# A change to a kernel

A Trainium2 kernel in raw Bass. Each change is traced through the code before it is run; then its result is given, and at the end why.

## The inputs

The reference program's inputs, by name, type and shape:

~~~text
x: float32 [12500, 64]
src: int32 [200000]
dst: int32 [200000]
edge_type_4: int32 [200000]
edge_weight: float32 [200000]
L0_gnn_W1: float32 [64, 64]
L0_gnn_b1: float32 [64]
L0_gnn_W2: float32 [64, 64]
L0_gnn_b2: float32 [64]
L1_gnn_W: float32 [4, 64, 64]
L1_gnn_b: float32 [4, 64]
L1_gnn_w_ih: float32 [192, 64]
L1_gnn_w_hh: float32 [192, 64]
L1_gnn_b_ih: float32 [192]
L1_gnn_b_hh: float32 [192]
L2_gnn_W1: float32 [64, 64]
L2_gnn_b1: float32 [64]
L2_gnn_W2: float32 [64, 64]
L2_gnn_b2: float32 [64]
L3_gnn_W: float32 [64, 128]
L3_gnn_b: float32 [64]
L3_gnn_gamma: float32 [64]
L3_gnn_beta: float32 [64]
~~~

## The kernel

This version passes the check below. Parts that the changes do not touch are left out, as marked.

~~~python
import math
from contextlib import ExitStack
import concourse.bass as bass
from concourse import mybir
# ... lines 5 to 10 stand in the diff
P = 128
N = 12500
E = 200000
D = 64
TYPES = 4
STEPS = 4
# ... lines 17 to 19 left out
NB = -(-N // P)
NBX = NB + 2 * CH
NCH = NB // CH
ROWS = -(-E // P)
VISITS = ROWS - 1 + NB
VT = -(-VISITS // P)
GRP = 10
HALF = GRP // 2
PITCH = D + 1
BANK = 512
GROUPS = VISITS // GRP
SPAN = GROUPS // 2
SLOTS = SPAN + NCH
PEEL = 6
RING = 30
RING_ROWS = RING * GRP
# ... lines 36 to 42 left out
GIN, GATED, MIXED, CONV, LAST, EDGE = 0, (1, 2, 3), 4, 5, 6, 7
WRITES_SUMS = {GIN: 0, 1: 0, 2: 0, 3: 0, MIXED: 4, CONV: 1}
SUMS_AT = [1]
for _n in range(EDGE):
    SUMS_AT.append(SUMS_AT[-1] + GROUPS + (SLOTS if _n in WRITES_SUMS else 0))
STAT_CH = 14
STAT = -(-GROUPS // STAT_CH) * STAT_CH
# ... lines 50 to 54 left out
HOLD = 4
TINY = 1e-20
FAR = 1 << 20
assert (GROUPS - 6) % HOLD == 0
assert GROUPS * GRP == VISITS and 2 * SPAN == GROUPS and SPAN % 2 == 1 and SLOTS % 2 == 0
assert NCH * CH == NB and BATCHES % 2 == 1 and RING % 2 == 0
assert all((k * BY_GRP[0]) >> BY_GRP[1] == k // GRP for k in range(ROWS + NB + 2 * GRP))
assert all((k * BY_SPAN[0]) >> BY_SPAN[1] == k // (2 * GRP) for k in range(VISITS))
assert all((k * BY_RING[0]) >> BY_RING[1] == k // RING_ROWS for k in range(ROWS))
def gnn_kernel(nc, x, dst_rows, src_cols, type_cols, row_ends, batch_ends, L0_W1, L0_b1, L0_W2, L0_b2, L1_Wt, L1_b,
               L1_wih, L1_whh, L1_bih, L1_bhh, L2_W1, L2_b1, L2_W2, L2_b2, L3_Wt, L3_b, L3_gamma, L3_beta, out):
    def dram(name, shape, dt):
        return nc.dram_tensor(name, shape, dt).ap()
    tab_gin = dram("tab_gin", [P * NBX, D], F32)
    tab_gated = [dram(f"tab_gated{i}", [P * NBX * TYPES, D], F32) for i in range(2)]
    tab_gcn = [dram(f"tab_gcn{i}", [P * NBX, D], F32) for i in range(2)]
    tab_edge = dram("tab_edge", [P * NBX, D], F32)
    x_gin = dram("x_gin", [P, NBX, D], F32)
    x_last = dram("x_last", [P, NBX, D], F32)
# ... lines 74 to 79 stand in the diff
        def sem(name):
            return ctx.enter_context(nc.semaphore(name))
        def sems(*names):
            return [sem(n) for n in names]
        def cut(t, at, shape):
            names = "abcd"[:len(shape)]
            lens = dict(zip(names[1:], shape[1:]))
            return t[:, at:at + math.prod(shape)].rearrange(f"p ({' '.join(names)}) -> p {' '.join(names)}", **lens)
        ps = ctx.enter_context(nc.psum_tensor("ps", [P, 8 * BANK], F32))
        RINGF = sb("RINGF", [P, RING_ROWS * PITCH])
        A = sb("A", [P, NBX * P])
        DLOC = sb("DLOC", [P, VT * P])
        IDX = sb("IDX", [P, VT * P], I32)
        IDX4 = sb("IDX4", [P, VT * P], I32)
        LISTS = sb("LISTS", [P, GROUPS * LPG], I32)
        OH = sb("OH", [P, 2, GRP, P])
        TEMP = sb("TEMP", [P, 4736])
# ... lines 97 to 101 left out
        IDENT = sb("IDENT", [P, P])
# ... lines 103 to 119 left out
        DUE = sb("DUE", [P, 2])
# ... lines 121 to 126 left out
        WG = sb("WG", [P, 4 * D])
        BG = sb("BG", [1, 2, 4 * D])
# ... lines 129 to 145 left out
        FIRST, CHUNK, FREE, LASTS, APART = (MORE[:, at:at + n] for at, n in (
            (0, GROUPS), (CHUNK_AT, SLOTS), (FREE_AT, BATCHES), (LAST_AT, 2), (APART_AT, SLOTS // 2)))
        PICK = cut(TEMP, 0, [2, CH, P])
        XG = cut(TEMP, 512, [2, CH * P])
        XT = cut(TEMP[0:PITCH, :], 1024, [2, CH * P])
        R1 = cut(TEMP[0:PITCH, :], 1536, [2, CH * P])
        RZ = cut(TEMP, 2048, [2, CH, P])
        NN = cut(TEMP, 2560, [2, CH, D])
        NEXT = cut(TEMP, 2816, [2, CH, D])
        DZ = cut(TEMP, 3072, [CH, D])
        CEN = cut(TEMP, 3200, [2, CH, D])
        SQ = cut(TEMP, 3456, [CH, D])
        TW = cut(TEMP, 3584, [2, CH * TYPES * D])
        LN = cut(TEMP, 4608, [2, 4, CH])
        OHf = OH[:, :, :, :].rearrange("p a u e -> p (a u e)")
        BELOW = cut(TEMP, 0, [NB, VT])
        EB = OHf[:, 0:VT * P].bitcast(I32).rearrange("p (g e) -> p g e", g=VT)
        DL16 = OHf[:, VT * P:VT * P + VT * P // 2].bitcast(BF16).rearrange("p (g e) -> p g e", g=VT)
        DVIS = cut(TEMP, 0, [VT, P])
        LOW = RINGF[:, NB * D:NB * D + VT * P].bitcast(I32)
        BLK = TEMP[0:1, 0:VT * P].bitcast(I32)
        VROW = TEMP[0:1, VT * P:VT * P + VISITS].bitcast(I32).rearrange("a (g u) -> a g u", u=GRP)
        KTMP = OHf[0:1, 0:VISITS].bitcast(I32).rearrange("a (g u) -> a g u", u=GRP)
        MASK = IDX4[:, :].bitcast(F32)
        AT = SLOT1
        OTS = cut(TEMP, 0, [2, GRP, P])
        DROW = TEMP[:, 2 * GRP * P:3 * GRP * P].bitcast(BF16).rearrange("p (h u e) -> p h u e", h=2, u=GRP)
        TOTALS = cut(TEMP, 3 * GRP * P, [2, P])
        JOINED, SQUARED = (OHf[:, k * 2 * GRP * D:(k + 1) * 2 * GRP * D].rearrange(
            "p (h u f) -> p h u f", h=2, u=GRP) for k in range(2))
        LOADED, MOVED = (cut(RINGF, k * 2 * GRP * D, [2, GRP, D]) for k in range(2))
        ACTED, REST = (cut(RINGF, (1 + k) * 4 * GRP * D, [HOLD, GRP, D]) for k in range(2))
        LOW16 = RINGF[:, 12 * GRP * D:14 * GRP * D].bitcast(BF16).rearrange("p (k u f) -> p k u f", k=HOLD, u=GRP)
# ... lines 179 to 185 stand in the diff
        ps_g = places[:, :, :, 0:HALF * PITCH].rearrange("p h a (u f) -> p h a u f", u=HALF)
        ps_u = places[:, :, :, 0:HALF * D].rearrange("p h a (u f) -> p h a u f", u=HALF)
        ps_ramp = [bank(2 * h)[:, BANK - P:BANK] for h in range(2)]
        ps_t, ps_t2 = bank(4)[:, 0:CH * P], bank(4)[:, CH * P:]
        ps_gate = [bank(5 + k).rearrange("p (c f) -> p c f", c=CH) for k in range(2)]
        ps_hid = [bank(5 + k)[0:D, 0:CH * P] for k in range(2)]
# ... lines 192 to 199 left out
        ends_in, x_in, w_in, typ_in, more_in = sems("ends_in", "x_in", "w_in", "typ_in", "more_in")
        iota_done, vnum_set, dve_done, below, totals, rows_known, rows_in = sems(
            "iota_done", "vnum_set", "dve_done", "below", "totals", "rows_known", "rows_in")
        cols_done, turned, tabled, blk_out, blk_in, loc_set, dloc_cast, dloc_out, due_set, due_turned = sems(
            "cols_done", "turned", "tabled", "blk_out", "blk_in", "loc_set", "dloc_cast", "dloc_out", "due_set",
            "due_turned")
        centred, squared, varred, rooted, normed, idx_set, table_out = sems(
            "centred", "squared", "varred", "rooted", "normed", "idx_set", "table_out")
        pool_go, pe_go, dve_go, act_go = sems("pool_go", "pe_go", "dve_go", "act_go")
        weights_set, root_deg, more_clear, at_in = sems("weights_set", "root_deg", "more_clear", "at_in")
        rows_gated = sems("rows_gated0", "rows_gated1")
        rows_other = sems("rows_other0", "rows_other1")
        onehot = sems("onehot0", "onehot1")
        batch_in, ring_free, product, sums, table_ready = sems(
            "batch_in", "ring_free", "product", "sums", "table_ready")
        s_picked, s_turned, s_copied, s_gated = sems("s_picked", "s_turned", "s_copied", "s_gated")
        s_relu, s_hidden, s_sig, s_pre, s_tanh, s_mix = sems(
            "s_relu", "s_hidden", "s_sig", "s_pre", "s_tanh", "s_mix")
        s_xs, s_sum, s_cen, s_sq, s_root, s_rstd, s_feat = sems(
            "s_xs", "s_sum", "s_cen", "s_sq", "s_root", "s_rstd", "s_feat")
        s_turned2, s_copied2, s_made, s_typed, s_conv = sems(
            "s_turned2", "s_copied2", "s_made", "s_typed", "s_conv")
        sent = sems("sent0", "sent1")
# ... lines 223 to 234 stand in the diff
            return (rows_gated, n - 1) if 1 <= n <= STEPS else (rows_other, max(0, n - STEPS))
        def positions(eng, span, *stages):
            def stages_at(p, i, r, tail):
                for lag, stage in stages:
                    odd = (r - lag) % 2
                    if isinstance(p, int):
                        if 0 <= p - lag < SLOTS:
                            stage(p - lag, odd, (p - lag) // 2, tail)
                    else:
                        stage(p - lag, odd, i + (r - lag - odd) // 2, tail)
            for p in range(PEEL):
                span(p)
                stages_at(p, p // 2, p % 2, False)
            with eng.Fori(PEEL // 2, SPAN // 2) as i:
                for r in range(2):
                    span(2 * i + r)
                    stages_at(2 * i + r, i, r, False)
            span(SPAN - 1)
            stages_at(SPAN - 1, SPAN // 2, 0, False)
            stages_at(SPAN, SPAN // 2, 1, True)
            with eng.Fori(SPAN // 2 + 1, SLOTS // 2) as i:
                for r in range(2):
                    stages_at(2 * i + r, i, r, True)
            for p in range(SLOTS, SLOTS + max(lag for lag, _ in stages)):
                stages_at(p, p // 2, p % 2, True)
        def groups_apart(eng, body):
            for h in range(2):
                body(h, h, 0)
            with eng.Fori(1, SPAN) as i:
                for h in range(2):
                    body(2 * i + h, h, i)
        def groups_in_fours(body):
            def of(eng):
                for g in range(6):
                    body(g, g % 2, g % HOLD, g // 2)
                with eng.Fori(0, (GROUPS - 6) // HOLD) as j:
                    for r in range(HOLD):
                        body(HOLD * j + 6 + r, r % 2, (6 + r) % HOLD, 2 * j + 3 + r // 2)
            return of
        def later(v, least=1):
            return not isinstance(v, int) or v >= least
        def group_cols(t, g):
            return t[:, bass.ds(g * GRP, GRP)]
        def chunk_of(t, c):
            return t[:, bass.ds(c, CH), :]
        def by_block(table, width):
            return table.rearrange("(p b t) f -> p b (t f)", p=P, b=NBX, t=width // D)
        @block.sync
        def _(sp):
# ... lines 284 to 312 left out
            for n in range(EDGE):
# ... lines 314 to 317 left out
                def free(b):
                    groups = sp.value_load(FREE[:, bass.ds(b - RING, 1)], min_val=1, max_val=GROUPS)
                    sp.wait_ge(product, n * GROUPS + groups)
                    sp.sem_inc(ring_free, 1)
                with sp.Fori(0, RING // 2 - 1) as i:
                    for h in range(2):
                        come(h, i * GRP + GRP)
                with sp.Fori(RING // 2 - 1, ODD_BATCHES - 1) as i:
# ... lines 326 to 336 left out
                if n == GIN:
                    sp.dma_start(AT.rearrange("a (g u) -> a g u", u=LPG)[:, :, 0:GRP],
                                 blk_dram.rearrange("g (a e) -> a (g e)", a=1)[:, 0:VISITS].rearrange(
                                     "a (g u) -> a g u", u=GRP)).then_inc(at_in, 16)
            def load_row(g, h):
                sp.dma_start(DROW[:, h, :, :].rearrange("p u e -> p (u e)"),
                             dloc_dram[bass.ds(g * GRP, GRP), :].rearrange("u e -> (u e)").partition_broadcast(P)
                             ).then_inc(drow_in[h], 16)
            def keep(g, h):
                sp.wait_ge(e_joined, g + 1)
                sp.dma_start(kept[:, bass.ds(g * GRP, GRP), :], JOINED[:, h, :, :]).then_inc(kept_out[h], 16)
            def load_and_keep(g, h):
# ... lines 349 to 354 stand in the diff
                load_row(h, h)
            with sp.Fori(1, SPAN) as i:
                for h in range(2):
                    load_and_keep(2 * i + h, h)
            for h in range(2):
                keep(GROUPS - 2 + h, h)
            for h in range(2):
                sp.wait_ge(kept_out[h], 16)
# ... lines 363 to 376 stand in the diff
                             ).then_inc(stored, 16)
            sp.wait_ge(stored, 32)
        @block.gpsimd
        def _(pool):
            kw = dict(allow_small_or_imprecise_dtypes=True)
            nc.gpsimd.iota(IOTAR[:, :], [[1, P]], base=0, channel_multiplier=0, **kw).then_inc(iota_done, 1)
            nc.gpsimd.iota(VIS[:, :], [[P, VT]], base=0, channel_multiplier=1, **kw).then_inc(iota_done, 1)
            nc.gpsimd.iota(BND[:, :], [[P, NB]], base=P, channel_multiplier=0, **kw).then_inc(iota_done, 1)
            nc.gpsimd.iota(IOB[:, :], [[1, NB]], base=1, channel_multiplier=0, **kw).then_inc(iota_done, 1)
            nc.gpsimd.iota(VROW, [[GRP, GROUPS], [1, GRP]], base=0, channel_multiplier=0).then_inc(vnum_set, 1)
            nc.gpsimd.iota(TWICE[:, :], [[CH, NCH]], base=-CH * NCH, channel_multiplier=0, **kw).then_inc(vnum_set, 1)
            nc.gpsimd.iota(TURN[:, :], [[1, NCH]], base=0, channel_multiplier=0).then_inc(vnum_set, 1)
            nc.gpsimd.iota(LASTROW[:, :], [[GRP, BATCHES]], base=GRP - 1, channel_multiplier=0).then_inc(vnum_set, 1)
            pool.wait_ge(rows_known, 1)
            for g in range(VT):
                nc.gpsimd.indirect_dma_start(
                    out=EB[:, g, :], out_offset=None, in_=dst_rows,
                    in_offset=bass.IndirectOffsetOnAxis(ap=TJ[:, g:g + 1], axis=0)).then_inc(rows_in, 16)
            def gather(n, table, index, pitch):
                rows, turn = rows_of(n)
                for b in range(BATCHES):
# ... lines 398 to 404 left out
                    elif b >= RING:
                        pool.wait_ge(e_joined, min(b - RING + REACH, GROUPS))
                        pool.sem_inc(pool_go, 1)
                    for k in range(b * GRP, min((b + 1) * GRP, ROWS)):
                        at = (k % RING_ROWS) * pitch
                        nc.gpsimd.indirect_dma_start(
                            out=RINGF[:, at:at + D], out_offset=None, in_=table,
                            in_offset=bass.IndirectOffsetOnAxis(ap=index[:, k:k + 1], axis=0)
# ... lines 413 to 423 left out
            pool.wait_ge(table_ready, 2 * CONV)
            gather(CONV, tab_gcn[0], IDX, D)
            pool.wait_ge(table_ready, 2 * LAST)
            gather(LAST, tab_gcn[1], IDX, D)
            pool.wait_ge(table_ready, 2 * EDGE)
            gather(EDGE, tab_edge, IDX, D)
            def low(g, k):
                pool.wait_ge(e_rest, g + 1)
                nc.gpsimd.tensor_tensor(LOW16[:, k, :, :], REST[:, k, :, :], MID16[:, k, :, :], ALU.subtract
                                        ).then_inc(e_low, 1)
            def split(g, h, k, i):
                pool.wait_ge(e_acted, g + 1)
                nc.gpsimd.tensor_tensor(REST[:, k, :, :], ACTED[:, k, :, :], HIGH16[:, k, :, :], ALU.subtract
                                        ).then_inc(e_rest, 1)
                if later(g):
                    low(g - 1, (k + 3) % HOLD)
            groups_in_fours(split)(pool)
            low(GROUPS - 1, (GROUPS - 1) % HOLD)
        @block.scalar
        def _(act):
            act.wait_ge(centred, 1)
            nc.scalar.activation(SUMS, H[:, :, :], ACT.Square).then_inc(squared, 1)
            nc.scalar.copy(FEAT, X0).then_inc(x_held, 1)
# ... lines 447 to 450 left out
            nc.scalar.copy(DL16, DVIS).then_inc(dloc_cast, 1)
            act.wait_ge(turned, 1)
            nc.scalar.copy(DLOC[:, :], ps[:, 0:VT * P]).then_inc(tabled, 1)
            act.wait_ge(turned, 2)
            nc.scalar.copy(BT[:, :], bank(4)[0:VT, 0:P]).then_inc(tabled, 1)
            act.wait_ge(loc_set, 1)
            def no_groups(p):
                pass
            def copied(n, rows):
                def stage(s, odd, i, tail):
                    act.wait_ge(s_turned, n * SLOTS + s + 1)
                    if later(s, 2) or n:
                        act.wait_ge(s_gated, n * SLOTS + s - 1)
                    nc.scalar.copy(XG[0:rows, odd, :], ps_t[0:rows, :]).then_inc(s_copied, 1)
                return stage
            def copied2(n, func):
                def stage(s, odd, i, tail):
                    act.wait_ge(s_turned2, n * SLOTS + s + 1)
                    if later(s, 2) or n:
                        act.wait_ge(s_made, n * SLOTS + s - 1)
                    nc.scalar.activation(XT[0:D, odd, :], ps_t2[0:D, :], func).then_inc(s_copied2, 1)
                return stage
            def hidden(s, odd, i, tail):
                act.wait_ge(s_gated, s + 1)
                if later(s, 2):
                    act.wait_ge(s_hidden, s - 1)
                nc.scalar.activation(R1[0:D, odd, :], ps_hid[odd], ACT.Relu, bias=B01[:, 0:1]).then_inc(s_relu, 1)
# ... lines 478 to 496 left out
            def fetch(s, odd, i, tail):
                c = act.value_load(CHUNK[:, bass.ds(s, 1)], min_val=0, max_val=NB + CH)
                if later(s, 2):
                    act.wait_ge(s_xs, SLOTS + s - 1)
                nc.scalar.dma_start(XIN[:, odd, :, :], chunk_of(x_gin, c)).then_inc(x_come[odd], 16)
            def store(table, turn):
                def stage(s, odd, i, tail):
                    c = act.value_load(CHUNK[:, bass.ds(s, 1)], min_val=0, max_val=NB + CH)
# ... lines 505 to 507 left out
            def send(n, table, width, done, turn):
                def stage(s, odd, i, tail):
                    c = act.value_load(CHUNK[:, bass.ds(s, 1)], min_val=0, max_val=NB + CH)
                    act.wait_ge(done, turn * SLOTS + s + 1)
                    nc.scalar.dma_start(chunk_of(by_block(table, width), c),
                                        TW[:, odd, 0:CH * width].rearrange("p (c f) -> p c f", c=CH)
                                        ).then_inc(sent[odd], 16)
                return stage
            def typed(n):
                def stage(s, odd, i, tail):
                    act.wait_ge(s_made, n * SLOTS + s + 1)
                    if later(s, 2) or n:
                        act.wait_ge(sent[odd], n * (8 * SLOTS) + i * 16)
                    nc.scalar.copy(TW[:, odd, :], bank(7)).then_inc(s_typed, 1)
                return stage
            positions(act, no_groups, (1, hidden), (0, copied(GIN, D)), (4, typed(GIN)),
                      (4, send(GIN, tab_gated[1], TYPES * D, s_typed, GIN)), (3, copied2(GIN, ACT.Copy)), (2, root(0)),
                      (2, store(x_gin, 0)))
            act.wait_ge(sums, SUMS_AT[1])
            nc.scalar.activation(SB[:, :], CNT[:, :], ACT.Sqrt, bias=ONES[:, 0:1]).then_inc(root_deg, 1)
            for n in GATED:
                positions(act, no_groups, (1, gates(n)), (0, copied(n, P)), (1, bent(n)), (3, typed(n)),
                          (3, send(n, tab_gated[(n + 1) % 2], TYPES * D, s_typed, n)), (2, copied2(n, ACT.Copy)))
            for h in range(2):
                act.wait_ge(x_out[h], SLOTS // 2 * 16)
# ... lines 533 to 539 stand in the diff
                act.wait_ge(e_joined, g + 1)
                nc.scalar.activation(SQUARED[:, h, :, :], JOINED[:, h, :, :], ACT.Square).then_inc(e_squared, 1)
            for h in range(2):
                square(h, h)
            with act.Fori(1, SPAN) as i:
                for h in range(2):
# ... lines 546 to 549 left out
        def _(pe):
# ... lines 551 to 553 left out
            for k in range(2):
                ins = nc.tensor.matmul(bank(5)[0:1, k * P:(k + 1) * P], DUE[:, k:k + 1], IDENT[:, :], start=True,
                                       stop=True)
            ins.then_inc(due_turned, 1)
            pe.wait_ge(cols_done, 1)
            for g in range(VT):
                ins = nc.tensor.transpose(ps[:, g * P:(g + 1) * P], DVIS[:, g, :], IDENT[:, :])
            ins.then_inc(turned, 1)
            nc.tensor.transpose(bank(4)[0:VT, 0:P], BJ128[:, :], IDENT[:, :]).then_inc(turned, 1)
            def load_many(table, g, most):
                values = []
                for q in range(QUADS):
                    _, regs = nc.values_load_multi_w_load_instructions(
                        table[:, bass.ds(g * LPG + 4 * q, 4)], engines=[mybir.EngineType.PE], min_val=0,
                        max_val=most, skip_runtime_bounds_check_because="at most ten blocks in a group")
                    values += list(regs)
                return values[:GRP]
            def zero(base):
                for k in range(2):
                    nc.tensor.matmul(ps[:, base + k * BANK:base + k * BANK + HALF * PITCH], ZERO[:, 0:P],
                                     ZERO[:, 0:HALF * PITCH], start=True, stop=True)
            def accumulate(base, place, width, onehots_, rows_):
                return nc.tensor.matmul(ps[:, base:][:, bass.ds(place, width)], onehots_, rows_, start=False,
                                        stop=False, skip_group_check=True)
            def products(n, width, slots, pitch):
                def group(p, h):
                    g, base = 2 * p + h, 2 * BANK * h
                    at = load_many(LOC, g, BANK + (HALF - 1) * PITCH)
                    rows = load_many(slots, g, (RING_ROWS - 1) * pitch)
                    needed = pe.value_load(LOC[:, bass.ds(g * LPG + GRP, 1)], min_val=1, max_val=BATCHES)
                    pe.wait_ge(onehot[h], n * SPAN + p + 1)
                    pe.sem_inc(pe_go, 1)
                    zero(base)
                    pe.wait_ge(batch_in, n * BATCHES + needed)
                    for u in range(GRP):
                        ins = accumulate(base, at[u], width, OH[:, h, u, :], RINGF[:, bass.ds(rows[u], width)])
                    ins.then_inc(product, 1)
# ... lines 591 to 594 left out
            def turn(n, width, lag):
                def stage(s, odd, i, tail):
                    pe.wait_ge(s_picked, n * SLOTS + s + 1)
                    pe.sem_inc(pe_go, 1)
                    if later(s) or n:
                        pe.wait_ge(s_copied, n * SLOTS + s)
                        pe.sem_inc(pe_go, 1)
                    if later(s, lag + 1) or n:
                        pe.wait_ge(s_copied2, n * SLOTS + (max(0, s - lag) if isinstance(s, int) else s - lag))
                        pe.sem_inc(pe_go, 1)
                    for k in range(CH):
                        ins = nc.tensor.transpose(ps_t[0:width, k * P:(k + 1) * P], PICK[:, odd, k, 0:width],
                                                  IDENT[:, :])
                    ins.then_inc(s_turned, 1)
                return stage
            def turn2(n, lag=None):
                def stage(s, odd, i, tail):
                    pe.wait_ge(s_feat, n * SLOTS + s + 1)
                    pe.sem_inc(pe_go, 1)
                    if later(s) or n:
                        pe.wait_ge(s_copied2, n * SLOTS + s)
                        pe.sem_inc(pe_go, 1)
                    if lag is not None:
                        turns = min(s + lag + 1, SLOTS) if isinstance(s, int) else s + lag + 1
                        pe.wait_ge(s_copied, n * SLOTS + turns)
                        pe.sem_inc(pe_go, 1)
                    for k in range(CH):
                        ins = nc.tensor.transpose(ps_t2[0:D, k * P:(k + 1) * P], NEXT[:, odd, k, :], IDENT[:, :])
                    ins.then_inc(s_turned2, 1)
                return stage
            def hidden(s, odd, i, tail):
                pe.wait_ge(s_copied, s + 1)
                pe.sem_inc(pe_go, 1)
                if later(s, 2):
                    pe.wait_ge(s_xs, s - 1)
                    pe.sem_inc(pe_go, 1)
                nc.tensor.matmul(ps_hid[odd], W01[:, :], XG[0:D, odd, :], start=True, stop=True).then_inc(s_gated, 1)
            def mlp_out(s, odd, i, tail):
                pe.wait_ge(s_relu, s + 1)
                pe.sem_inc(pe_go, 1)
                for k in range(CH):
                    ins = nc.tensor.matmul(ps_x[odd][:, k, :], R1[:, odd, k * P:(k + 1) * P], W02[:, :], start=True,
                                           stop=True)
                ins.then_inc(s_hidden, 1)
            def gates(n):
                def stage(s, odd, i, tail):
                    pe.wait_ge(s_copied, n * SLOTS + s + 1)
                    pe.sem_inc(pe_go, 1)
# ... lines 643 to 646 left out
                    pe.sem_inc(pe_go, 1)
                    nc.tensor.matmul(bank(5 + odd), ONE16[:, :], BG3[:, :], start=True, stop=True)
                    for k in range(CH):
                        ins = nc.tensor.matmul(ps_gate[odd][:, k, :], XG[:, odd, k * P:(k + 1) * P], WG[:, :],
                                               start=False, stop=False, skip_group_check=True)
                    ins.then_inc(s_gated, 1)
                return stage
            def make(n, out_, rows, weights, done, turn_):
                def stage(s, odd, i, tail):
                    pe.wait_ge(s_copied2, n * SLOTS + s + 1)
                    pe.sem_inc(pe_go, 1)
                    if later(s) or turn_:
                        pe.wait_ge(done, turn_ * SLOTS + s)
                        pe.sem_inc(pe_go, 1)
                    for k in range(CH):
                        ins = nc.tensor.matmul(out_[:, k, :], XT[0:rows, odd, k * P:(k + 1) * P], weights,
                                               start=True, stop=True)
                    ins.then_inc(s_made, 1)
# ... lines 665 to 671 left out
            for n in GATED:
                positions(pe, products(n, D, SLOT, D), (1, gates(n)), (0, turn(n, P, 2)),
                          (3, make(n, ps_type, PITCH, WT[:, :], s_typed, n)), (2, turn2(n, 2)))
            positions(pe, products(MIXED, D, SLOT, D), (1, gates(MIXED)), (0, turn(MIXED, P, 3)),
                      (4, make(MIXED, ps_conv, D, W2[:, 0, :], s_conv, 0)), (3, turn2(MIXED, 3)))
            positions(pe, products(CONV, D, SLOT, D), (1, make(CONV, ps_conv, D, W2[:, 1, :], s_conv, 1)),
                      (0, turn2(CONV)))
            positions(pe, products(LAST, D, SLOT, D),
                      (2, make(LAST, ps_vu, D, W3[:, :, :].rearrange("p a f -> p (a f)"), s_conv, 2)),
                      (1, turn2(LAST)))
# ... lines 682 to 685 left out
            def pick_u(g, h):
                at = load_many(AT, g, (NB - 1) * P)
                pe.wait_ge(e_turned, g + 1)
                if later(g, 2):
                    pe.wait_ge(e_joined, g - 1)
                for u in range(GRP):
                    ins = nc.tensor.matmul(ps_u[:, h, u // HALF, u % HALF, :], OTS[:, h, u, :],
                                           Af[:, D:][:, bass.ds(at[u], D)], start=True, stop=True)
                ins.then_inc(e_picked, 1)
            def total_group(g, h):
                if not isinstance(g, int) or g < GROUPS - 1:
                    pick_u(g + 1, 1 - h)
                pe.wait_ge(e_squared, g + 1)
                for w, table in enumerate((JOINED, SQUARED)):
                    for u in range(0, GRP, 2):
                        ins = nc.tensor.matmul(ps_stat[w][:, bass.ds(2 * g, 2)],
                                               table[:, h, u:u + 2, :].rearrange("p u f -> p (u f)"),
                                               MASK[:, bass.ds(g * GRP + u, 2)], start=False, stop=False,
                                               skip_group_check=True)
                ins.then_inc(e_counted, 1)
            pick_u(0, 0)
            total_group(0, 0)
            with pe.Fori(0, SPAN - 1) as i:
                total_group(2 * i + 1, 1)
                total_group(2 * i + 2, 0)
            total_group(GROUPS - 1, 1)
            pe.wait_ge(stat_wide, 1)
            for w in range(2):
                for u in range(2):
                    ins = nc.tensor.matmul(ps[:, w * D:(w + 1) * D], TOTALS[:, w, :], IDENT[:, u * D:(u + 1) * D],
                                           start=u == 0, stop=u == 1)
            ins.then_inc(stat_sum, 1)
            pe.wait_ge(e_moved, 1)
# ... lines 719 to 731 stand in the diff
        def _(dve):
            count = [0]
            def link(ins):
                count[0] += 1
                ins.then_inc(dve_done, 1)
                dve.wait_ge(dve_done, count[0])
# ... lines 738 to 751 left out
            V.tensor_scalar(IDENT[:, :], IOTAR[:, :], VIS[:, 0:1], None, ALU.is_equal)
            dve.wait_ge(ends_in, 16)
            link(V.tensor_copy(ENDF[:, :], ENDS[:, :]))
            link(V.tensor_tensor(BELOW[:, :, :], ENDF[:, :].unsqueeze(1).broadcast_to([P, NB, VT]),
                                 BND[:, :].unsqueeze(2).broadcast_to([P, NB, VT]), ALU.is_lt))
# ... lines 757 to 765 left out
            def over_f(t):
                return t[:, 0:NB].unsqueeze(2).broadcast_to([P, NB, D])
# ... lines 768 to 783 left out
            for g in range(VT):
                ins = V.tensor_scalar(DVIS[:, g, :], EB[:, g, :], BJ128[:, g:g + 1], None, ALU.subtract)
            ins.then_inc(cols_done, 1)
# ... lines 787 to 850 left out
            total, rest = BG[:, 0, :], BG[:, 1, :]
            link(V.tensor_tensor(total, total, rest, ALU.add))
            for part in range(3):
                one = BG3[32 * part:32 * part + 1, :].rearrange("a (k f) -> a k f", k=CH)
                link(V.tensor_copy(one, total.unsqueeze(1).broadcast_to([1, CH, 4 * D])))
                if part < 2:
                    link(V.tensor_copy(rest, one[:, 0, :]))
                    link(V.tensor_tensor(total, total, rest, ALU.subtract))
# ... lines 859 to 867 left out
            for h in range(2):
                V.tensor_copy(ps_ramp[h], IOTAR[:, :])
# ... lines 870 to 873 left out
            def onehots(g, h):
                cols = group_cols(DLOC, g)
                return V.tensor_tensor(OH[:, h, :, :], ps_ramp[h].unsqueeze(1).broadcast_to([P, GRP, P]),
                                       cols.unsqueeze(2).broadcast_to([P, GRP, P]), ALU.is_equal)
            def window(g):
                b = dve.value_load(FIRST[:, bass.ds(g, 1)], min_val=0, max_val=NB - GRP)
                return (A3[:, bass.ds(b, GRP), 0:D].rearrange("p (a u) f -> p a u f", a=2),
                        CNT[:, bass.ds(b, GRP)].rearrange("p (a u) -> p a u", a=2))
# ... lines 882 to 886 left out
            def summed(n, p, tail):
                return SUMS_AT[n] + (GROUPS if tail else 2 * p + 2) + written_before(n, p)
            def sum_edges(n):
                def span(p):
                    for h in range(2):
                        g = 2 * p + h
                        into, counts = window(g)
                        dve.wait_ge(product, n * GROUPS + g + 1)
                        dve.sem_inc(dve_go, 1)
                        dve.wait_ge(sums, summed(n, p, False) - 2 + h)
                        ins = V.tensor_tensor(into, into, ps_g[:, h, :, :, 0:D], ALU.add)
                        if n == GIN:
# ... lines 899 to 905 stand in the diff
            def chunk(s):
                return dve.value_load(CHUNK[:, bass.ds(s, 1)], min_val=0, max_val=NB + CH)
            def sums_of(c):
                return chunk_of(A3, c)[:, :, 0:D]
            def feat_of(c):
                return chunk_of(A3, c)[:, :, D:P]
            def pick(n, clear):
                def stage(s, odd, i, tail):
                    c = chunk(s)
                    if later(s, 2) or n:
                        dve.wait_ge(s_turned, n * SLOTS + s - 1)
                        dve.sem_inc(dve_go, 1)
                    dve.wait_ge(sums, summed(n, s, tail))
                    dve.sem_inc(dve_go, 1)
                    width = D if n == GIN else P
                    V.tensor_copy(PICK[:, odd, :, 0:width], chunk_of(A3, c)[:, :, 0:width]).then_inc(s_picked, 1)
                    if clear:
                        dve.wait_ge(s_picked, n * SLOTS + s + 1)
                        dve.sem_inc(dve_go, 1)
                        V.tensor_copy(sums_of(c), NONE[:, :, :]).then_inc(sums, 1)
                return stage
            def centre(turn, s, odd):
                at = turn * SLOTS + s
                dve.wait_ge(s_xs, at + 1)
                V.tensor_reduce(LN[:, odd, 0, :], XS[:, odd, :, :], AX_X, ALU.add).then_inc(s_sum, 1)
                dve.wait_ge(s_sum, at + 1)
                V.scalar_tensor_tensor(CEN[:, odd, :, :], LN[:, odd, 0, :].unsqueeze(2).broadcast_to([P, CH, D]),
                                       -1.0 / D, XS[:, odd, :, :], ALU.mult, ALU.add).then_inc(s_cen, 1)
            def scaled(n, turn, feat):
                def stage(s, odd, i, tail):
# ... lines 936 to 939 left out
                    dve.sem_inc(dve_go, 1)
                    by = LN[:, odd, 3, :].unsqueeze(2).broadcast_to([P, CH, D])
                    if feat:
                        V.scalar_tensor_tensor(into, CEN[:, odd, :, :], 0.0, by, ALU.max, ALU.mult)
                    if later(s, 2) or n:
                        dve.wait_ge(s_turned2, n * SLOTS + s - 1)
                        dve.sem_inc(dve_go, 1)
# ... lines 947 to 949 left out
            def after_mlp(s, odd, i, tail):
                held = feat_of(chunk(s))
                dve.wait_ge(s_hidden, s + 1)
                dve.sem_inc(dve_go, 1)
                if later(s, 2):
                    dve.wait_ge(x_out[odd], i * 16)
                    dve.sem_inc(dve_go, 1)
                V.scalar_tensor_tensor(XS[:, odd, :, :], ps_x[odd], 0.0, held, ALU.max, ALU.add).then_inc(s_xs, 1)
                centre(0, s, odd)
            def pre(n):
                def stage(s, odd, i, tail):
                    at = ((n - 1) * SLOTS + s) * 2
# ... lines 962 to 964 left out
                    dve.wait_ge(s_pre, at + 1)
# ... lines 966 to 968 left out
            def mixed(n, s, odd, feat, at):
# ... lines 970 to 972 left out
                dve.wait_ge(s_mix, at + 1)
                V.tensor_tensor(DZ, gate[:, :, D:2 * D], RZ[:, odd, :, D:2 * D], ALU.mult).then_inc(s_mix, 1)
                dve.wait_ge(s_mix, at + 2)
            def mix(n):
                def stage(s, odd, i, tail):
# ... lines 978 to 981 left out
                    dve.sem_inc(dve_go, 1)
                    V.tensor_tensor(NEXT[:, odd, :, :], DZ, ps_gate[odd][:, :, 0:D], ALU.add).then_inc(s_feat, 1)
                return stage
            def mix_last(s, odd, i, tail):
                feat, at = feat_of(chunk(s)), (STEPS - 1) * SLOTS * 2 + s * 3
                mixed(MIXED, s, odd, feat, at)
                V.tensor_tensor(CEN[:, odd, :, :], DZ, ps_gate[odd][:, :, 0:D], ALU.add).then_inc(s_mix, 1)
                dve.wait_ge(s_mix, at + 3)
                dve.sem_inc(dve_go, 1)
# ... lines 991 to 994 left out
                dve.sem_inc(dve_go, 1)
                V.tensor_copy(feat, XS[:, odd, :, :])
            def convolved(n, turn, lag):
                def stage(s, odd, i, tail):
# ... lines 999 to 1001 left out
                    dve.sem_inc(dve_go, 1)
                    dve.wait_ge(sent[odd], n * (8 * SLOTS) + i * 16)
                    dve.sem_inc(dve_go, 1)
                    dve.wait_ge(sums, SUMS_AT[n] + (GROUPS if tail else 2 * (s + lag) + 2) + s)
                    V.tensor_tensor(sums_of(c), ps_conv, by, ALU.mult).then_inc(sums, 1)
                    V.tensor_tensor(TW[:, odd, 0:CH * D].rearrange("p (c f) -> p c f", c=CH), ps_conv, by, ALU.mult
                                    ).then_inc(s_conv, 1)
                return stage
            def normal(c, to, k, ins_at):
                for b in range(CH):
                    ins = V.scalar_tensor_tensor(to[:, b:b + 1, :], A3[:, bass.ds(c + b, 1), 0:D],
                                                 DINV[:, bass.ds(c + b, 1)], ps_b[k].unsqueeze(1), ALU.mult, ALU.add)
                ins.then_inc(ins_at, 1)
            def conv_in(s, odd, i, tail):
                c = chunk(s)
                dve.wait_ge(sums, summed(CONV, s, tail))
                dve.sem_inc(dve_go, 1)
                dve.wait_ge(s_turned2, CONV * SLOTS + s - 1)
                dve.sem_inc(dve_go, 1)
                normal(c, NEXT[:, odd, :, :], 0, s_feat)
            def last_in(s, odd, i, tail):
                c = chunk(s)
                at = (STEPS - 1) * SLOTS * 2 + SLOTS * 3 + s
                dve.wait_ge(sums, summed(LAST, s, tail))
                dve.sem_inc(dve_go, 1)
                dve.wait_ge(s_feat, LAST * SLOTS + s - 1)
                dve.sem_inc(dve_go, 1)
                normal(c, CEN[:, odd, :, :], 1, s_mix)
                dve.wait_ge(s_mix, at + 1)
                dve.sem_inc(dve_go, 1)
# ... lines 1032 to 1034 left out
            def edge_out(s, odd, i, tail):
                c = chunk(s)
                dve.wait_ge(s_made, LAST * SLOTS + s + 1)
                dve.sem_inc(dve_go, 1)
                dve.wait_ge(sent[odd], LAST * (8 * SLOTS) + i * 16)
                V.tensor_copy(TW[:, odd, 0:CH * D].rearrange("p (c f) -> p c f", c=CH), ps_vu[:, :, 0:D])
                V.tensor_copy(feat_of(c), ps_vu[:, :, D:P]).then_inc(s_conv, 1)
            positions(dve, sum_edges(GIN), (0, pick(GIN, True)), (3, scaled(GIN, 0, True)), (2, after_mlp))
            for n in GATED:
                dve.wait_ge(s_feat, n * SLOTS)
                positions(dve, sum_edges(n), (0, pick(n, True)), (2, mix(n)), (1, pre(n)))
            dve.wait_ge(s_feat, MIXED * SLOTS)
            dve.wait_ge(root_deg, 1)
            link(V.reciprocal(DINV[:, :], SB[:, :]))
            positions(dve, sum_edges(MIXED), (0, pick(MIXED, False)), (3, scaled(MIXED, 1, False)), (2, mix_last),
                      (1, pre(MIXED)), (4, convolved(MIXED, 0, 4)))
            for k in range(2):
                link(V.tensor_copy(ps_b[k], BC[:, k, :]))
# ... lines 1053 to 1058 stand in the diff
            link(V.tensor_scalar(CNT[:, :], CNT[:, :], 1.0, None, ALU.max))
            link(V.reciprocal(CNT[:, :], CNT[:, :]))
            V.memset(SUMS, 0.0).then_inc(e_added, 1)
            def turned_onehots(g, h, i):
                dve.wait_ge(drow_in[h], i * 16 + 16)
                if later(g, 2):
                    dve.wait_ge(e_picked, g - 1)
                V.tensor_tensor(OTS[:, h, :, :], DROW[:, h, :, :], ps_lane.unsqueeze(1).broadcast_to([P, GRP, P]),
                                ALU.is_equal).then_inc(e_turned, 1)
            def load_rows(g):
                rows = []
                for q in range(QUADS):
                    _, regs = nc.values_load_multi_w_load_instructions(
                        SLOT[:, bass.ds(g * LPG + 4 * q, 4)], engines=[mybir.EngineType.DVE], min_val=0,
# ... lines 1073 to 1075 left out
            def join(g, h, i):
                rows = load_rows(g)
                needed = dve.value_load(LOC[:, bass.ds(g * LPG + GRP, 1)], min_val=1, max_val=BATCHES)
                dve.wait_ge(e_picked, g + 1)
                dve.sem_inc(dve_go, 1)
                if later(g, 2):
                    dve.wait_ge(kept_out[h], i * 16)
                    dve.sem_inc(dve_go, 1)
                    dve.wait_ge(e_counted, g - 1)
                    dve.sem_inc(dve_go, 1)
                dve.wait_ge(batch_in, EDGE * BATCHES + needed)
                for u in range(GRP):
                    ins = V.tensor_tensor(JOINED[:, h, u, :], RINGF[:, bass.ds(rows[u], D)],
                                          ps_u[:, h, u // HALF, u % HALF, :], ALU.add)
                ins.then_inc(e_joined, 1)
# ... lines 1091 to 1093 left out
            with dve.Fori(1, SPAN) as i:
# ... lines 1095 to 1098 left out
            join(GROUPS - 1, 1, SPAN - 1)
            bias, gamma, beta = (BC[:, k, :] for k in (2, 3, 4))
            dve.wait_ge(e_counted, GROUPS)
            parts = STAT // STAT_CH
            for w in range(2):
                for u in range(2):
                    at = (2 * w + u) * parts
                    link(V.tensor_reduce(SB[:, at:at + parts], ps_stat[w].rearrange(
                        "p (a b u) -> p a b u", b=STAT_CH, u=2)[:, :, :, u], AX_X, ALU.add))
                    link(V.tensor_reduce(SA[:, 2 * w + u:2 * w + u + 1], SB[:, at:at + parts], AX_X, ALU.add))
            for w in range(2):
                for u in range(2):
                    half = slice(u * D, (u + 1) * D)
                    link(V.tensor_copy(TOTALS[half, w, :], SA[half, 2 * w + u:2 * w + u + 1].broadcast_to([D, P])))
# ... lines 1113 to 1129 left out
            for h in range(2):
                dve.wait_ge(kept_out[h], SPAN * 16)
                dve.sem_inc(dve_go, 1)
            def edge_add(g, h):
                into, _ = window(g)
                dve.wait_ge(e_product, g + 1)
# ... lines 1136 to 1145 stand in the diff
                if real:
                    dve.wait_ge(kept_in[h], i * 16 + 16)
# ... lines 1148 to 1155 stand in the diff
                                           ALU.max).then_inc(e_acted, 1)
            groups_in_fours(sum_step)(dve)
            for g in range(GROUPS, GROUPS + 2):
                sum_step(g, g % 2, g % HOLD, 0)
            link(V.tensor_tensor(FEAT, ST[:, S_SCALE:S_SCALE + 1, :].broadcast_to([P, NB, D]), over_f(CNT), ALU.mult))
            for h in range(2):
                edge_add(GROUPS - 2 + h, h)
            dve.wait_ge(e_added, GROUPS + 1)
            dve.sem_inc(dve_go, 1)
            dve.wait_ge(x3_in, 16)
            for k in range(2):
                half = slice(k * NB // 2, (k + 1) * NB // 2)
                link(V.tensor_tensor(SUMS[:, half, :], SUMS[:, half, :], FEAT[:, half, :], ALU.mult))
# ... lines 1169 to 1203 left out
~~~

## The check

Each version is built for the chip and then run in the instruction-level simulator with its race detector on. The run must end, and the outputs must be finite and agree with the reference within bounds. A version can fail by a data race, a semaphore race, a deadlock, NaN or inf, wrong values, a read of memory that it has not written, or a refusal by the build. The simulator fills memory that was never written with NaN and refuses most reads of bytes that still belong to an earlier tile. The race detector takes semaphore waits and drains, with what follows from them, as order. Queue order serves between TensorE's matmuls and transposes, except in the row-tile case below; on another engine it does not order a compute instruction's write after an earlier compute instruction's read, whatever the distance. It also counts as data races, when nothing orders them, two engines on one PSUM bank and 32-partition quadrant, reads included; two matmuls from different row tiles of one tiling mode into one bank and quadrant; and two Pool instructions in which different Q7 cores both read or both write the same 16 partitions, the cores being counted from each operand's start partition. A wait on an engine's compute instruction covers its earlier compute instructions. Most reads of SBUF or PSUM bytes last written under another tensor's name are refused, padding included.

## Change 1, to the kernel above

~~~diff
--- before.py
+++ after.py
@@ -5,6 +5,7 @@
 F32 = mybir.dt.float32
 I32 = mybir.dt.int32
 BF16 = mybir.dt.bfloat16
+FP8 = mybir.dt.float8e4
 ALU = mybir.AluOpType
 ACT = mybir.ActivationFunctionType
 AX_X = mybir.AxisListType.X
@@ -74,6 +75,7 @@
     kept = dram("kept", [P, VISITS, D], F32)
     blk_dram = dram("blk_dram", [VT, P], I32)
     dloc_dram = dram("dloc_dram", [VT * P, P], BF16)
+    shorts = dram("shorts", [P, VISITS, P], FP8)
     with ExitStack() as ctx:
         def sb(name, shape, dt=F32):
             return ctx.enter_context(nc.sbuf_tensor(name, shape, dt))
@@ -179,7 +181,8 @@
         X3 = cut(RINGF, 14 * GRP * D, [NB, D])
         HIGH16, MID16 = (t.rearrange("p k u f -> p (k u f)").bitcast(BF16).rearrange(
             "p (k u f w) -> p k u f w", k=HOLD, u=GRP, w=2)[:, :, :, :, 1] for t in (ACTED, REST))
-        OH16 = OHf[:, 0:GRP * P].bitcast(BF16).rearrange("p (h u e) -> p h u e", h=2, u=GRP)
+        SHORT = TEMP[:, 0:GRP * P // 2].bitcast(FP8).rearrange("p (h u e) -> p h u e", h=2, u=GRP)
+        OH8 = OHf[:, 0:GRP * P].bitcast(FP8).rearrange("p (k u e) -> p k u e", k=HOLD, u=GRP)
         def bank(k):
             return ps[:, k * BANK:(k + 1) * BANK]
         places = ps[:, 0:4 * BANK].rearrange("p (h a c) -> p h a c", h=2, a=2)
@@ -223,12 +226,14 @@
         x_come, x_out = sems("x_come0", "x_come1"), sems("x_out0", "x_out1")
         x3_in, x_held = sems("x3_in", "x_held")
         kept_out, kept_in, drow_in = (sems(f"{n}0", f"{n}1") for n in ("kept_out", "kept_in", "drow_in"))
+        short_out, short_in = (sems(f"{n}0", f"{n}1") for n in ("short_out", "short_in"))
+        short_set = sem("short_set")
         stat_wide, stat_sum, stat_var, stat_root, mask_set = sems(
             "stat_wide", "stat_sum", "stat_var", "stat_root", "mask_set")
         e_turned, e_picked, e_joined, e_squared, e_counted = (
             sem(f"e_{n}") for n in ("turned", "picked", "joined", "squared", "counted"))
-        e_moved, e_acted, e_rest, e_low, e_onehot, e_product, e_added = (
-            sem(f"e_{n}") for n in ("moved", "acted", "rest", "low", "onehot", "product", "added"))
+        e_moved, e_acted, e_rest, e_low, e_product, e_added = (
+            sem(f"e_{n}") for n in ("moved", "acted", "rest", "low", "product", "added"))
         result, stored = sems("result", "stored")
         block = ctx.enter_context(nc.Block())
         def rows_of(n):
@@ -349,6 +354,8 @@
                 sp.wait_ge(e_turned, g - 1)
                 load_row(g, h)
                 keep(g - 2, h)
+            def load_short(g, h, k):
+                sp.dma_start(OH8[:, k, :, :], shorts[:, bass.ds(g * GRP, GRP), :]).then_inc(short_in[h], 16)
             for h in range(2):
                 sp.wait_ge(sent[h], EDGE * (8 * SLOTS))
             for h in range(2):
@@ -363,14 +370,20 @@
                 sp.dma_start(LOADED[:, h, :, :], kept[:, h * GRP:(h + 1) * GRP, :]).then_inc(kept_in[h], 16)
             for h in range(2):
                 sp.wait_ge(kept_out[h], SPAN * 16)
+            sp.wait_ge(e_counted, GROUPS)
+            for g in range(HOLD):
+                load_short(g, g % 2, g)
             for h in range(2):
                 sp.wait_ge(x_out[h], SLOTS * 16)
             sp.dma_start(X3, x_last[:, 0:NB, :]).then_inc(x3_in, 16)
-            with sp.Fori(1, SPAN) as i:
-                for h in range(2):
-                    sp.wait_ge(e_moved, 2 * i + (h - 1))
-                    sp.dma_start(LOADED[:, h, :, :], kept[:, bass.ds((2 * i + h) * GRP, GRP), :]
-                                 ).then_inc(kept_in[h], 16)
+            def load_group(g, h, k, i):
+                if later(g, 2):
+                    sp.wait_ge(e_moved, g - 1)
+                    sp.dma_start(LOADED[:, h, :, :], kept[:, bass.ds(g * GRP, GRP), :]).then_inc(kept_in[h], 16)
+                if later(g, HOLD):
+                    sp.wait_ge(e_product, g - HOLD + 1)
+                    load_short(g, h, k)
+            groups_in_fours(load_group)(sp)
             for k in range(2):
                 sp.wait_ge(result, k + 1)
                 sp.dma_start(out[:, k * NB // 2:(k + 1) * NB // 2, :], X3[:, k * NB // 2:(k + 1) * NB // 2, :]
@@ -533,7 +546,17 @@
             positions(act, no_groups, (3, root(1)), (1, gates(MIXED)), (0, copied(MIXED, P)),
                       (1, bent(MIXED)), (3, copied2(MIXED, ACT.Copy)), (0, fetch),
                       (4, send(MIXED, tab_gcn[0], D, s_conv, 0)))
-            positions(act, no_groups, (0, copied2(CONV, ACT.Relu)), (1, send(CONV, tab_gcn[1], D, s_conv, 1)))
+            def shorten(p):
+                for h in range(2):
+                    g = 2 * p + h
+                    act.wait_ge(onehot[h], CONV * SPAN + p + 1)
+                    if later(p, 1):
+                        act.wait_ge(short_out[h], p * 16)
+                    nc.scalar.copy(SHORT[:, h, :, :], OH[:, h, :, :], saturate=False).then_inc(short_set, 1)
+                    act.wait_ge(short_set, g + 1)
+                    nc.scalar.dma_start(shorts[:, bass.ds(g * GRP, GRP), :], SHORT[:, h, :, :]
+                                        ).then_inc(short_out[h], 16)
+            positions(act, shorten, (0, copied2(CONV, ACT.Relu)), (1, send(CONV, tab_gcn[1], D, s_conv, 1)))
             positions(act, no_groups, (1, copied2(LAST, ACT.Copy)), (0, root(2)), (0, store(x_last, 2)),
                       (2, send(LAST, tab_edge, D, s_conv, 2)))
             def square(g, h):
@@ -719,13 +742,16 @@
             def sum_group(g, h, k, i):
                 base = 2 * BANK * h
                 at = load_many(LOC, g, BANK + (HALF - 1) * PITCH)
-                pe.wait_ge(e_onehot, g + 1)
+                pe.wait_ge(short_in[h], i * 16 + 16)
                 pe.sem_inc(pe_go, 1)
+                if later(g, 2):
+                    pe.wait_ge(e_added, g)
+                    pe.sem_inc(pe_go, 1)
                 zero(base)
                 pe.wait_ge(e_low, g + 1)
                 for u in range(GRP):
                     for part in (HIGH16[:, k, u, :], MID16[:, k, u, :], LOW16[:, k, u, :]):
-                        ins = accumulate(base, at[u], D, OH16[:, h, u, :], part)
+                        ins = accumulate(base, at[u], D, OH8[:, k, u, :], part)
                 ins.then_inc(e_product, 1)
             groups_in_fours(sum_group)(pe)
         @block.vector
@@ -899,7 +925,11 @@
                             ins = V.tensor_tensor(counts, counts, ps_g[:, h, :, :, D], ALU.add)
                         ins.then_inc(sums, 1)
                         if not isinstance(p, int) or p < SPAN - 1:
+                            if n == CONV:
+                                dve.wait_ge(short_set, g + 1)
                             onehots(g + 2, h).then_inc(onehot[h], 1)
+                if n == LAST:
+                    dve.wait_ge(short_set, GROUPS)
                 for h in range(2):
                     onehots(h, h).then_inc(onehot[h], 1)
                 return span
@@ -1053,6 +1083,9 @@
             positions(dve, sum_edges(CONV), (0, conv_in), (1, convolved(CONV, 1, 1)))
             positions(dve, sum_edges(LAST), (1, scaled(LAST, 2, False)), (0, last_in), (2, edge_out))
             dve.wait_ge(s_conv, 3 * SLOTS)
+            for h in range(2):
+                dve.sem_inc(dve_go, 1)
+                dve.wait_ge(short_out[h], SPAN * 16)
             V.tensor_copy(ps_lane, VIS[:, 0:1])
             link(V.tensor_scalar(MASK, DLOC[:, :], 0.0, None, ALU.is_ge))
             V.scalar_tensor_tensor(MASK, DLOC[:, :], P - 0.5, MASK, ALU.is_lt, ALU.mult).then_inc(mask_set, 1)
@@ -1136,10 +1169,6 @@
                 dve.sem_inc(dve_go, 1)
                 dve.wait_ge(e_added, g + 1)
                 V.tensor_tensor(into, into, ps_g[:, h, :, :, 0:D], ALU.add).then_inc(e_added, 1)
-            def short_onehots(g, h):
-                V.tensor_tensor(OH16[:, h, :, :], ps_ramp[h].unsqueeze(1).broadcast_to([P, GRP, P]),
-                                group_cols(DLOC, g).unsqueeze(2).broadcast_to([P, GRP, P]),
-                                ALU.is_equal).then_inc(e_onehot, 1)
             middle = ps_mid.unsqueeze(1).broadcast_to([P, GRP, D])
             def sum_step(g, h, k, i):
                 real = not isinstance(g, int) or g < GROUPS
@@ -1148,8 +1177,6 @@
                     V.tensor_tensor(MOVED[:, h, :, :], LOADED[:, h, :, :], middle, ALU.subtract).then_inc(e_moved, 1)
                 if later(g, 4):
                     edge_add(g - 4, h)
-                if later(g, 2):
-                    short_onehots(g - 2, h)
                 if real:
                     dve.wait_ge(e_moved, g + 1)
                     V.scalar_tensor_tensor(ACTED[:, k, :, :], MOVED[:, h, :, :], SLOPE, MOVED[:, h, :, :], ALU.mult,
~~~

### Trace

1. Inventory, in diff order.
   - `FP8` dtype alias.
   - DRAM `shorts` [128, 1660, 128] fp8.
   - `OH16` goes. `SHORT` is TEMP floats 0:640 as fp8 [2,10,128]; `OH8` is OHf floats 0:1280 as fp8 [4,10,128].
   - Semaphores `short_out[2]`, `short_in[2]`, `short_set` arrive; `e_onehot` goes.
   - SP: `load_short`; four early loads behind `e_counted`; `load_group` through `groups_in_fours`.
   - ACT: `shorten` in CONV, a cast of OH to SHORT and a store to `shorts`.
   - PE: `sum_group` waits on `short_in[h]` and `e_added` and reads `OH8[:, k]`.
   - DVE: waits on `short_set` in CONV and at LAST, and on `short_out` before the edge phase; `short_onehots` is removed.

2. Constants. NB = 98, ROWS = 1563, VISITS = 1660, GROUPS = 166, SPAN = 83. SHORT needs 2·10·128 = 2560 bytes = 640 floats. OH8 needs 4·10·128 = 5120 bytes = 1280 floats, and OHf has 2560. The shapes agree. No new SBUF is taken.

3. Does SHORT trample live TEMP? Floats 0:640 are PICK (0:512) and the start of XG. CONV has no `pick`, `copied` or `gates`; it uses NEXT at 2816, XT at 1024 and TW at 3584. The last MIXED readers are PE's `turn` and `gates`. ACT's first `shorten` waits `onehot[0]` at 5·83+1, given by `sum_edges(CONV)` after DVE has completed MIXED's `convolved`. That stage reads `ps_conv`, made by PE after those reads, but its wait is among lines left out. ACT's own `send(MIXED...)` waits `s_conv` as well. Nothing printed contradicts the order.

4. `shorten` counts. p=0: `onehot[h] >= 416`, no `short_out` wait, `short_set` becomes 1, then 2. p=40: `short_out[h] >= 640` means 40 stores have landed, so SHORT[h] is free. p=82: `short_out[h] >= 1312`, and `short_set` ends at 166. Only one store per `short_out[h]` is in flight, so its full count is unambiguous.

5. Can DVE overwrite OH while ACT reads it? In CONV, `onehots(g + 2, h)` follows `dve.wait_ge(short_set, g + 1)`, ACT's read of group g. The last two groups are covered by `short_set, GROUPS` before LAST's first one-hots. PE's reads are covered by the existing `product` waits.

6. Does that make a cycle? DVE at position p needs ACT's `shorten(p)`, which follows ACT's position p-1. That position needs `s_turned2` of p-1 and `s_conv` of p-2, which come from DVE's position p-1. The one-hot for p was also made at DVE's position p-1. No cycle.

7. TEMP afterwards: OTS covers SHORT, and DVE waits `short_out[h] >= 1328` (83·16) before the edge phase. The reads of `shorts` follow through DVE, `e_turned`, PE and `e_counted`. All 1660 visits are written, so nothing unwritten is loaded.

8. OH8 lies over JOINED (OHf 0:1280). SP waits `kept_out[h] >= 1328` and `e_counted >= 166` before the first `load_short`. `e_counted` follows `e_squared`, so the reads by PE, ACT and DMA are over.

9. Removed `e_onehot`: it also held PE's `zero(base)` behind `edge_add(g-2)`. The new wait is `e_added >= g`; the memset gives 1 and `edge_add(g-2)` raises it to g. For g=2 that is `edge_add(0)`, count 2. For g=0 and 1 the printed `pe.wait_ge(e_moved, 1)` covers DVE's earlier PSUM reads. Correct.

10. `load_group` progress. At g=4 SP waits `e_moved >= 3`, then `e_product >= 1`; groups 0 to 3 have their data, so both come. At g=100 `e_product >= 97` needs product 96, whose `e_added` wait is on `edge_add(94)`, made at DVE's step 98, whose `kept` load SP has already issued. No deadlock appears.

11. Does `short_in[h]` identify which load landed? The early loop is `for g in range(HOLD): load_short(g, g % 2, g)` with no wait inside. So `short_in[0]` receives 16 from group 0 and 16 from group 2, both in flight; `short_in[1]` likewise from groups 1 and 3. PE's wait for g=0 is `pe.wait_ge(short_in[h], i * 16 + 16)`, that is 16. The sixteen increments can include some from group 2's transfer, or be all of them. The Trainium skill's DMA page says completion is not FIFO per issuing engine, and that two DMAs in flight on one semaphore can satisfy a count before the first has landed.

12. Does another line close it? PE also waits `e_low`, which descends from `kept_in`, another transfer. SP never waits on `short_in`. In the steady loop, at g=8 SP waits only `e_moved >= 7` and `e_product >= 5` (group 4 done), so group 6's load, on the same semaphore, may still be in flight. PE's wait for group 6 is 64 (i=3), while group 8 adds towards 80. Contrast `kept_in[h]`: `load_group(g)` waits `e_moved >= g-1`, so load g-2 was consumed before load g on that semaphore. Four slots with two semaphores lose that property.

13. Operands. The stationary operand becomes fp8 with a bf16 moving operand, and ACT writes fp8 to SBUF with `saturate=False`. The Trainium skill does not say whether that mixture or argument is accepted. No printed rule refuses it; 0 and 1 are exact in fp8.

14. Weighing: buffers, counts and PSUM order close. The fault is the shared `short_in[h]` of steps 11 and 12, present on every run since the first four loads are issued back to back. Its unordered reads of OH8 could also be called a data race, but the cause is a wait that two DMAs' increments can meet. The forecast is a semaphore race at PE's first `short_in` waits; a build refusal over fp8 is the smaller risk.

Verdict before the run: it fails with a semaphore race (chance of passing: 10 in 100).

### Result

The version failed with a semaphore race.

~~~text
SemaphoreRace: PE (I-72591) waits for semaphore $186 short_in0 >= 16, which can be met by SP (I-1014) (incremented it to 16) and also by SP (I-1016) (incremented it to 32): on hardware the wait may pass after either.
~~~

## Trying a fix

Step 11 found it: PE's wait `short_in0 >= 16` can be met by I-1014 (group 0) or I-1016 (group 2), both in flight. In the steady loop of step 12 two loads on one semaphore may also be in flight. Each of the four `OH8` slots needs its own semaphore and per-slot count.

~~~diff
--- before.py
+++ after.py
@@ -227,5 +227,6 @@
         x3_in, x_held = sems("x3_in", "x_held")
         kept_out, kept_in, drow_in = (sems(f"{n}0", f"{n}1") for n in ("kept_out", "kept_in", "drow_in"))
-        short_out, short_in = (sems(f"{n}0", f"{n}1") for n in ("short_out", "short_in"))
+        short_out = sems("short_out0", "short_out1")
+        short_in = sems("short_in0", "short_in1", "short_in2", "short_in3")
         short_set = sem("short_set")
         stat_wide, stat_sum, stat_var, stat_root, mask_set = sems(
@@ -356,5 +357,5 @@
                 keep(g - 2, h)
             def load_short(g, h, k):
-                sp.dma_start(OH8[:, k, :, :], shorts[:, bass.ds(g * GRP, GRP), :]).then_inc(short_in[h], 16)
+                sp.dma_start(OH8[:, k, :, :], shorts[:, bass.ds(g * GRP, GRP), :]).then_inc(short_in[k], 16)
             for h in range(2):
                 sp.wait_ge(sent[h], EDGE * (8 * SLOTS))
@@ -743,5 +744,5 @@
                 base = 2 * BANK * h
                 at = load_many(LOC, g, BANK + (HALF - 1) * PITCH)
-                pe.wait_ge(short_in[h], i * 16 + 16)
+                pe.wait_ge(short_in[k], i * 8 + (16 - k // 2 * 8))
                 pe.sem_inc(pe_go, 1)
                 if later(g, 2):
~~~

The previous load on load g+4's semaphore is load g, and SP issues load g+4 after `e_product >= g + 1`, hence after PE's wait for g. The counts give 16 for groups 0 to 3, 32 for 4 to 7 and 48 for group 8. Two more semaphores should fit. The main risk is a fault hidden until now, in the fp8 by bf16 products or in PE's order against left-out DVE lines; the printed order suggests none. Chance of passing: 80 in 100.

The patched version passed the check.

The pass confirms that the waits on `short_in` are no longer reported and that the fp8 by bf16 products stay within the bounds; the patched version was not run on a chip. The patch cures the fault and keeps the four slots and all overlap between loads. "Each of the four `OH8` slots needs its own semaphore" is too strong: a wait between the two loads on one semaphore would also do, at the cost of that overlap.

## Why change 1 failed

The deciding rule comes from the Trainium skill's DMA page: two DMAs in flight on one semaphore let a count pass before the first has landed.

A chip could be harmed too: by that page, PE could read part of group 0's one-hots stale. The kernel before the change made them on DVE under `e_onehot`, without these DMAs.

The trace in hindsight. Steps 11 and 12 decided it, with the right cause. One phrase in step 11 is false: the sixteen increments can "be all of them" from group 2. Both loads span 128 partitions, so 16 engines each, and on one engine a semaphore write lands only after that engine's earlier writes. Group 2's sixteen would bring the count to 32; a count of 16 can be at most eight engines' pairs, which still leaves eight engines' shares of group 0 unlanded.

Step 3 rested partly on left-out lines. Step 13's doubt about fp8 is settled for the build and the simulator by the patched version's pass. The overlap of loads on one semaphore that step 12 found in the steady loop is not in the message, which names PE's wait for 16 alone; the patched version lacks it, since each slot has its own semaphore.

To carry over. When a DMA buffer grows from two slots to four, check that each new load on a semaphore is ordered after the consumer's wait for the previous load on it, or after that load's full count has arrived. Here one semaphore for each slot gives the first of these, because a slot is loaded again only after its last use.
